# A change to a kernel

A Trainium2 kernel in raw Bass. Each change is traced through the code before it is run; then its result is given, and at the end why.

## The inputs

From the reference program:

~~~python
kernel_name = 'mk_xattn_seq_d2_seqx_r4_e066d5'
~~~

The reference program's inputs, by name, type and shape:

~~~text
x: float32 [8, 256, 512]
ctx_2048: float32 [8, 256, 512]
mask_1x1xSxS2_fc1: float32 [1, 1, 256, 256]
mask_Bx1xSxS2_ff1: float32 [8, 1, 256, 256]
mask_Bx1xSxS2_ff0: float32 [8, 1, 256, 256]
L0_xattn_ln1_s: float32 [512]
L0_xattn_ln1_b: float32 [512]
L0_xattn_w_qkv: float32 [512, 1536]
L0_xattn_b_qkv: float32 [1536]
L0_xattn_w_ao: float32 [512, 512]
L0_xattn_b_ao: float32 [512]
L0_xattn_ln2_s: float32 [512]
L0_xattn_ln2_b: float32 [512]
L0_xattn_w_q: float32 [512, 512]
L0_xattn_b_q: float32 [512]
L0_xattn_w_kv: float32 [512, 1024]
L0_xattn_b_kv: float32 [1024]
L0_xattn_w_co: float32 [512, 512]
L0_xattn_b_co: float32 [512]
L0_xattn_ln3_s: float32 [512]
L0_xattn_ln3_b: float32 [512]
L0_xattn_w1: float32 [512, 2048]
L0_xattn_b1: float32 [2048]
L0_xattn_w2: float32 [2048, 512]
L0_xattn_b2: float32 [512]
L1_xattn_Wq: float32 [512, 512]
L1_xattn_bq: float32 [512]
L1_xattn_Wk: float32 [512, 128]
L1_xattn_bk: float32 [128]
L1_xattn_Wv: float32 [512, 128]
L1_xattn_bv: float32 [128]
L1_xattn_Wo: float32 [512, 512]
L1_xattn_bo: float32 [512]
L1_xattn_gamma: float32 [512]
L1_xattn_beta: float32 [512]
~~~

## The kernel

This version passes the check below. Parts that the changes do not touch are left out, as marked.

~~~python
from collections import namedtuple
from contextlib import ExitStack, contextmanager
import concourse.bass as bass
import numpy as np
from concourse import mybir
F32 = mybir.dt.float32
F32R = mybir.dt.float32r
ALU = mybir.AluOpType
ACT = mybir.ActivationFunctionType
P = 128
BATCHES, TOKENS, D = 8, 256, 512
TOK = TOKENS // P
KT = D // P
# ... lines 14 to 19 stand in the diff
GELU_C, GELU_A = 0.7978845608028654, 0.044715
def at(batch, per, extra=0):
    r, k = batch
    return r * (2 * per) + (k * per + extra)
def wait(eng, sem, value):
    if not isinstance(value, int) or value > 0:
        eng.wait_ge(sem, value)
def passed(eng, sem, value, count):
    wait(eng, sem, value)
    if not isinstance(value, int):
        eng.sem_inc(count, 1)
def nxt(batch):
    return batch[0], batch[1] + 1
def prv(batch):
    return batch[0], batch[1] - 1
# ... lines 35 to 45 left out
def passes(nc, out, stationary, moving, first, last):
    (sh, sl), (mh, ml) = stationary, moving
    nc.tensor.matmul(out, sh, mh, start=first, stop=False)
    nc.tensor.matmul(out, sh, ml, start=False, stop=False)
    return nc.tensor.matmul(out, sl, mh, start=False, stop=last)
def chunks_of(w, high, low, rows, at_col, scale=None):
    n = w.shape[1]
    for k in range(rows // P):
        for c in range(0, n, 512):
# ... lines 55 to 73 stand in the diff
    return vector.rearrange("(a n) -> a n", a=1).broadcast_to([P, n])
def attention_stage(nc, ctx, name, shared, out, *, q_src, weights, biases, norm, mask, mask_kind,
                    enc, heads, kv_heads, first_stage=False):
    x, mean, rstd, stats, ident, banks = (shared[n] for n in ("x", "mean", "rstd", "stats", "ident", "banks"))
# ... lines 78 to 108 stand in the diff
    prob = sb("prob", [P, PROBS, TOK, TOKENS])
    ring = prob[:, :, :, :].rearrange("p s t n -> p s (t n)")
# ... lines 111 to 166 stand in the diff
    block = ctx.enter_context(nc.Block())
# ... lines 168 to 175 stand in the diff
            for b in range(BATCHES):
                sp.dma_start(x[:, TOK * b:TOK * (b + 1), :],
# ... lines 178 to 184 stand in the diff
            src = rows[n] if isinstance(n, int) else rows[bass.ds(n, 1)].rearrange("a p d -> (a p) d")
            sp.dma_start(enc_in[:, :], src).then_inc(s.enc_loaded, 16)
        def load_mask(b):
            n = at(b, 1)
            src = mask[0:1] if mask_kind == "shared" else mask[bass.ds(n, 1)] if not isinstance(n, int) else mask[n:n + 1]
# ... lines 190 to 221 stand in the diff
                load_enc(p, 1)
            for u in order:
                stack(u, p)
        over_batches(sp, step)
    @block.gpsimd
    def _(pool):
        if first_stage:
            nc.gpsimd.memset(ident[:, :], 0.0).then_inc(shared["ident_in"], 1)
            pool.wait_ge(shared["ident_in"], 1)
# ... lines 231 to 246 stand in the diff
            buf = p[1] % mask_bufs
            pool.wait_ge(s.mask_loaded, at(p, 16, 16) if mask_kind != "shared" else 16)
            pool.sem_inc(s.pool_passed, 1)
            a, c = (1.0, -10000.0) if multiply else (0.0, -1.0)
            nc.gpsimd.tensor_scalar(offset[:, buf, :, :], masks[:, buf, :, :], a, c, ALU.subtract,
                                    ALU.mult).then_inc(s.offset_in, 1)
        def bias_x(b):
            wait(pool, s.normed, at(b, TOK, TOK))
            for t in range(TOK):
                tile = x[:, bass.ds(at(b, TOK, t), 1), :] if not isinstance(at(b, 1), int) else x[:, at(b, TOK, t):at(b, TOK, t) + 1, :]
                nc.gpsimd.tensor_tensor(tile, tile, o_bias[:, :].rearrange("p (a d) -> p a d", a=1),
# ... lines 258 to 285 stand in the diff
        act.wait_ge(s.neg_bias, 1)
        def high(j, p):
            u = uses[j]
            bank = proj_bank[j % 2]
            act.wait_ge(s.proj_done, at(p, NP, j + 1))
            if u[0] in ("turn_x", "turn_enc"):
# ... lines 292 to 311 stand in the diff
        def evacuate(u, b):
            act.wait_ge(s.turned, at(b, NU, u + 1))
            if u % QUAD < 2:
# ... lines 315 to 362 stand in the diff
                    src = xn[:, t, :]
                else:
                    pe.wait_ge(s.enc_loaded, at(p, 16 * TOK, 16 * (t + 1)))
# ... lines 366 to 399 stand in the diff
            wait(pe, s.pt_odd if u % 2 else s.pt_even, at(b, NU // 2, u // 2))
            for kt in range(TOK):
                for t in range(TOK):
                    c = kt * TOKENS + t * P
                    ins = nc.tensor.transpose(pt_bank[u % 2][:, c:c + P], prob[:, u % PROBS, t, kt * P:(kt + 1) * P], ident[:, :])
            ins.then_inc(s.turned, 1)
        def times_values(q, b):
            g = q // QPG
            pe.wait_ge(s.pt_even, at(b, NU // 2, 2 * (q + 1)))
            pe.wait_ge(s.pt_odd, at(b, NU // 2, 2 * (q + 1)))
# ... lines 410 to 415 left out
            for kt in range(TOK):
                for i in range(QUAD):
                    u = q * QUAD + i
                    h = head_of(u)
                    if small:
                        c = HD * (1 - q % 2)
                        v = value[:, b[1] % 2, kt, h // REP, c:c + 2 * HD]
                    else:
                        v = value[:, b[1] % 2, kt, h * HD:(h + 1) * HD]
# ... lines 425 to 462 stand in the diff
        if norm:
            if first_stage:
                for i in range(TILES):
                    if i % TOK == 0:
                        dve.wait_ge(s.x_in, 16 * BATCHES)
# ... lines 468 to 479 stand in the diff
        def tile_of(arr, n):
            return arr[:, n:n + 1] if isinstance(n, int) else arr[:, bass.ds(n, 1)]
        def normalise(t, p):
            wait(dve, s.proj_done, at(prv(p), NP, index[("turn_x", 1)] + 1))
            n = at(p, TOK, t)
            src = x[:, n:n + 1, :] if isinstance(n, int) else x[:, bass.ds(n, 1), :]
# ... lines 486 to 488 left out
            else:
                ins = nc.vector.tensor_copy(dst, src)
            ins.then_inc(s.normed, 1)
        def low(j, p):
            u = uses[j]
            bank = proj_bank[j % 2]
# ... lines 495 to 504 stand in the diff
                return
            dve.wait_ge(s.high_done, at(p, NH, highs.index(u) + 1))
            if u[0] in ("turn_x", "turn_enc"):
                c = slice(u[1] * P, (u[1] + 1) * P)
# ... lines 509 to 517 stand in the diff
            ins.then_inc(s.proj_free, 1)
        def add_out(t, b):
            dve.wait_ge(s.out_done, at(b, TOK, t + 1))
# ... lines 521 to 527 stand in the diff
            n = at(b, TOK, t)
            tile = x[:, n, :] if isinstance(n, int) else x[:, bass.ds(n, 1), :]
            st = stats[:, n, :] if isinstance(n, int) else stats[:, bass.ds(n, 1), :]
            nc.vector.bn_stats(st, tile).then_inc(s.stats_done, 1)
# ... lines 532 to 597 stand in the diff
    done = shared["moments_done"]
    for i in range(TILES):
        nc.vector.bn_aggr(moments[:, i, :], stats[:, i, :]).then_inc(done, 1)
    shared["n_moments"] += TILES
    nc.vector.wait_ge(done, shared["n_moments"])
    nc.vector.tensor_copy(mean[:, :], moments[:, :, 0])
    return nc.vector.tensor_scalar(rstd[:, :], moments[:, :, 1], eps, None, ALU.add)
def mlp_stage(nc, ctx, shared, w1, b1, w2, b2, norm):
    x, mean, rstd, stats, ident, banks = (shared[n] for n in ("x", "mean", "rstd", "stats", "ident", "banks"))
    F = w1.shape[1]
    FT = F // P
    PAIRS = FT // 2
    HELD = 4
    def sb(n, shape, dt=F32):
        return ctx.enter_context(nc.sbuf_tensor(f"mlp_{n}", shape, dt))
# ... lines 613 to 615 left out
    xt_hi, xt_lo = sb("xt_hi", [P, KT, TOKENS], F32R), sb("xt_lo", [P, KT, TOKENS], F32R)
    ring = sb("ring", [P, STAGED, 2 * TOKENS])
# ... lines 618 to 621 left out
    hid_bank, out_bank, turn_bank = banks[0:4], [banks[4], banks[7]], banks[5:7]
# ... lines 623 to 627 left out
    chunks = (list(chunks_of(w1, w1_hi, w1_lo, D, 0)) + list(chunks_of(w2, w2_hi, w2_lo, F, 0, 0.5)))
# ... lines 629 to 638 left out
        for dst, src in ((b1_col[:, :], b1.rearrange("(j p) -> p j", p=P)), (b2_row[:, :], row_of(b2, D)),
                         (n_scale[:, :], row_of(norm[0], D)), (n_bias[:, :], row_of(norm[1], D))):
# ... lines 641 to 767 left out
        def normalise(t, p):
            wait(dve, s.turned, at(p, 2))
            n = at(p, TOK, t)
            src = x[:, n:n + 1, :] if isinstance(n, int) else x[:, bass.ds(n, 1), :]
            nc.vector.tensor_scalar(xn[:, t:t + 1, :], src, tile_of(mean, n), tile_of(rstd, n), ALU.subtract,
                                    ALU.mult).then_inc(s.normed, 1)
# ... lines 774 to 801 left out
    scale = ctx.enter_context(nc.sbuf_tensor("last_scale", [P, D], F32))
    bias = ctx.enter_context(nc.sbuf_tensor("last_bias", [P, D], F32))
# ... lines 804 to 841 left out
        before = set(nc.free_semaphores)
# ... lines 843 to 854 left out
def build(nc, a, out):
    with ExitStack() as ctx:
        shared = {"x_dram": a["x"]}
        for n, shape in (("x", [P, TILES, D]), ("mean", [P, TILES]), ("rstd", [P, TILES]),
                         ("stats", [P, TILES, 6]), ("moments", [P, TILES, 2]), ("ident", [P, P])):
            shared[n] = ctx.enter_context(nc.sbuf_tensor(n, shape, F32))
        shared["banks"] = [ctx.enter_context(nc.psum_tensor(f"bank{i}", [P, 512], F32)) for i in range(8)]
        shared["ident_in"] = ctx.enter_context(nc.semaphore("ident_in"))
        shared["moments_done"] = ctx.enter_context(nc.semaphore("moments_done"))
# ... lines 864 to 866 left out
        qkv, bqkv, kv, bkv = L0["w_qkv"], L0["b_qkv"], L0["w_kv"], L0["b_kv"]
# ... lines 868 to 896 left out
    for name, value in inputs.items():
# ... lines 898 to 904 left out
~~~

## The check

Each version is built for the chip and then run in the instruction-level simulator with its race detector on. The run must end, and the outputs must be finite and agree with the reference within bounds. A version can fail by a data race, a semaphore race, a deadlock, NaN or inf, wrong values, a read of memory that it has not written, or a refusal by the build. The simulator fills memory that was never written with NaN and refuses most reads of bytes that still belong to an earlier tile. The race detector takes semaphore waits and drains, with what follows from them, as order. Queue order serves between TensorE's matmuls and transposes, except in the row-tile case below; on another engine it does not order a compute instruction's write after an earlier compute instruction's read, whatever the distance. It also counts as data races, when nothing orders them, two engines on one PSUM bank and 32-partition quadrant, reads included; two matmuls from different row tiles of one tiling mode into one bank and quadrant; and two Pool instructions in which different Q7 cores both read or both write the same 16 partitions, the cores being counted from each operand's start partition. A wait on an engine's compute instruction covers its earlier compute instructions. Most reads of SBUF or PSUM bytes last written under another tensor's name are refused, padding included.

## Change 1, to the kernel above

~~~diff
--- before.py
+++ after.py
@@ -14,6 +14,7 @@
 TILES = BATCHES * TOK
 GROUPS = D // P
 QUAD = 4
+ROWS = 32
 PROBS = 4
 STAGED = 4
 BIG = 3.0e38
@@ -55,19 +56,22 @@
             m = min(512, n - c)
             yield (w[k * P:(k + 1) * P, c:c + m], high[:, k, at_col + c:at_col + c + m],
                    low[:, k, at_col + c:at_col + c + m], scale)
-def load_chunks(sp, chunks, ring, s):
-    for n, (src, _, _, _) in enumerate(chunks):
+def load_chunks(sp, chunks, ring, s, start=0, end=None):
+    for n, (src, _, _, _) in list(enumerate(chunks))[start:end]:
         wait(sp, s.w_split, n - STAGED + 1)
         sp.dma_start(ring[:, n % STAGED, 0:src.shape[1]], src).then_inc(s.w_in[n % STAGED], 16)
-def high_chunks(nc, act, chunks, ring, s):
-    for n, (src, high, _, scale) in enumerate(chunks):
+def landed(ring, n, shape):
+    chunk = ring[:, n % STAGED, 0:int(np.prod(shape[1:]))]
+    return chunk if len(shape) == 2 else chunk.rearrange("p (g c) -> p g c", g=shape[1])
+def high_chunks(nc, act, chunks, ring, s, start=0, end=None):
+    for n, (src, high, _, scale) in list(enumerate(chunks))[start:end]:
         act.wait_ge(s.w_in[n % STAGED], 16 * (n // STAGED + 1))
-        nc.scalar.activation(high, ring[:, n % STAGED, 0:src.shape[1]], ACT.Copy,
+        nc.scalar.activation(high, landed(ring, n, high.shape), ACT.Copy,
                              scale=1.0 if scale is None else scale).then_inc(s.w_high, 1)
-def low_chunks(nc, dve, chunks, ring, s):
-    for n, (src, high, low, scale) in enumerate(chunks):
+def low_chunks(nc, dve, chunks, ring, s, start=0, end=None):
+    for n, (src, high, low, scale) in list(enumerate(chunks))[start:end]:
         dve.wait_ge(s.w_high, n + 1)
-        nc.vector.scalar_tensor_tensor(out=low, in0=ring[:, n % STAGED, 0:src.shape[1]],
+        nc.vector.scalar_tensor_tensor(out=low, in0=landed(ring, n, high.shape),
                                        scalar=1.0 if scale is None else scale, in1=high.bitcast(F32),
                                        op0=ALU.mult, op1=ALU.subtract).then_inc(s.w_split, 1)
 def row_of(vector, n):
@@ -78,31 +82,32 @@
     HD = D // heads
     KVD = kv_heads * HD
     REP = heads // kv_heads
-    K = 3 * HD
+    K = 3 * ROWS
     NU = heads
     NQ = NU // QUAD
     PER_GROUP = P // HD
+    CLASSES = P // ROWS
+    HALF = NU // 2
     QPG = PER_GROUP // QUAD
     QS = -1.0 / float(np.sqrt(HD))
     multiply = mask_kind != "added"
     mask_bufs = 1 if mask_kind == "shared" else 2
     small = HD < 32
     LAG = 3
+    TAIL = LAG + 3
     def sb(n, shape, dt=F32):
         return ctx.enter_context(nc.sbuf_tensor(f"{name}_{n}", shape, dt))
     q_w, k_w, v_w, o_w = weights
     q_b, k_b, v_b, o_b = biases
-    KB = KVD // P
-    cols = {"q": 0, "k": D, "v": D + KVD, "o": D + 2 * KVD}
-    NC = 2 * D + 2 * KVD
+    cols = {"q": 0, "k": D, "o": 2 * D, "v": 3 * D}
+    NC = 3 * D + KVD
     w_hi, w_lo = sb("w_hi", [P, KT, NC], F32R), sb("w_lo", [P, KT, NC], F32R)
     xn = sb("xn", [P, TOK, D])
     enc_in = sb("enc_in", [P, D]) if enc is not None else None
     xt_hi, xt_lo = sb("xt_hi", [P, KT, TOKENS], F32R), sb("xt_lo", [P, KT, TOKENS], F32R)
-    part_hi, part_lo = sb("part_hi", [P, 2, 2, TOKENS], F32R), sb("part_lo", [P, 2, 2, TOKENS], F32R)
-    q_stack = sb("q_stack", [K, heads, TOKENS], F32R)
-    k_bufs = 2 if small else 1
-    k_stack = sb("k_stack", [K, k_bufs, kv_heads, TOKENS], F32R)
+    part_slots = 4 if small else 2
+    part_hi, part_lo = (sb(n, [P, part_slots, 2, TOKENS], F32R) for n in ("part_hi", "part_lo"))
+    q_stack, k_stack = (sb(n, [K, D // ROWS, TOKENS], F32R) for n in ("q_stack", "k_stack"))
     value = sb("value", [P, 2, TOK, kv_heads, 3 * HD]) if small else sb("value", [P, 2, TOK, D])
     masks = sb("masks", [P, mask_bufs, TOK, TOKENS])
     offset = sb("offset", [P, mask_bufs, TOK, TOKENS]) if multiply else masks
@@ -111,56 +116,86 @@
     neg_max, sums, inv = (sb(n, [P, PROBS, TOK]) for n in ("neg_max", "sums", "inv"))
     prob_t = sb("prob_t", [P, 2 * QUAD, TOK, TOKENS])
     ctx_hi, ctx_lo = sb("ctx_hi", [P, GROUPS, TOKENS], F32R), sb("ctx_lo", [P, GROUPS, TOKENS], F32R)
-    q_bias, k_bias = sb("q_bias", [P, GROUPS]), sb("k_bias", [P, KB])
+    q_bias, k_bias = sb("q_bias", [P, GROUPS]), sb("k_bias", [P, GROUPS])
     v_bias, o_bias = sb("v_bias", [P, KVD]), sb("o_bias", [P, D])
     if norm:
         n_scale, n_bias = sb("n_scale", [P, D]), sb("n_bias", [P, D])
     score_bank, pt_bank = banks[0:2], banks[2:4]
     ctx_bank, proj_bank = [banks[4], banks[7]], banks[5:7]
+    def out_bank(t):
+        return proj_bank[(out_at + t) % 2][:, :]
     w_in = [ctx.enter_context(nc.semaphore(f"{name}_w_in{i}")) for i in range(STAGED)]
     stacked = {}
     s = semaphores(nc, ctx, name, """
         const_in w_high w_split x_in neg_bias value_zero stats_in std_in rstd_in
         normed scaled affine enc_loaded mask_loaded offset_in
-        proj_done high_done proj_free scores_done masked maxed exp_done inv_done prob_done
+        proj_done high_done proj_free scores_done masked k_bias_zero weight_zero maxed exp_done inv_done prob_done
         turned pt_even pt_odd pv_done ctx_high ctx_split out_done x_biased out_added stats_done
         sp_passed pool_passed dve_passed""", w_in=w_in, stacked=stacked)
-    uses = []
-    if enc is not None:
-        uses += [("turn_enc", 0), ("turn_enc", 1)]
+    if small:
+        table = [("turn_x", 0, 3, 3, None), ("turn_x", 1, 4, 4, None), ("q", 0, 6, 7, 0), ("q", 1, 8, 9, 1),
+                 ("turn_enc", 0, 10, 10, None), ("turn_enc", 1, 12, 12, None), ("k", 0, 17, 19, 2),
+                 ("k", 1, 21, 23, 3), ("v", 0, 24, 25, None), ("v", 1, 26, 27, None)]
+        out_slots, out_at, ctx_slots = (12, 13, 14, 15), 6, (17, 20, 28, 36)
+    elif enc is not None:
+        table = [("turn_x", 0, 3, 3, None), ("turn_x", 1, 4, 4, None), ("q", 0, 5, 6, 0), ("q", 1, 7, 8, 1),
+                 ("turn_enc", 0, 8, 8, None), ("turn_enc", 1, 9, 9, None), ("k", 0, 10, 11, 0),
+                 ("k", 1, 14, 15, 0), ("v", 0, 16, 17, None), ("v", 1, 18, 19, None)]
+        out_slots, out_at, ctx_slots = (11, 12, 12, 13), 7, (14, 15, 17, 20)
     else:
-        uses += [("turn_x", 0), ("turn_x", 1)]
-    uses += [("v", 0)] if small else [("v", 0), ("v", 1)]
-    uses += [("k", 0)] if small else [("k", 0), ("k", 1)]
-    if enc is not None:
-        uses += [("turn_x", 0), ("turn_x", 1)]
-    uses += [("q", 0), ("q", 1)]
+        table = [("turn_x", 0, 3, 3, None), ("turn_x", 1, 4, 4, None), ("k", 0, 5, 6, 0), ("q", 0, 7, 8, 1),
+                 ("k", 1, 12, 13, 0), ("q", 1, 14, 15, 1), ("v", 0, 16, 17, None), ("v", 1, 18, 19, None)]
+        out_slots, out_at, ctx_slots = (9, 10, 11, 12), 4, (13, 14, 16, 20)
+    uses = [u[:2] for u in table]
+    halves = [u[2:4] for u in table]
+    part_slot = {u[:2]: u[4] for u in table if u[4] is not None}
     NP = len(uses)
     assert NP % 2 == 0
     index = {u: j for j, u in enumerate(uses)}
     highs = [u for u in uses if u[0] != "v"]
     NH = len(highs)
     parts = [u for u in uses if u[0] in "qk"]
+    order = sorted(parts, key=lambda u: (u[1], index[u]))
     stacked.update({u: ctx.enter_context(nc.semaphore(f"{name}_stacked_{u[0]}{u[1]}")) for u in parts})
-    blocks = {u: min(2, KB) if u[0] == "k" else 2 for u in parts}
-    n_dma = {u: 3 * PER_GROUP for u in parts}
-    gap = (NU - 3) / (NP + 1)
-    slot_of = {j: int(3 + (j + 1) * gap) for j in range(NP)}
-    slot_of[NP - 1] = NU + 1
-    SLOTS = NU + LAG + 3
-    def uses_at(t):
-        return [j for j in range(NP) if slot_of[j] == t]
+    N_DMA = 3 * CLASSES
+    N_CONST = 7 if small else 6 if norm else 4
+    def in_slot(t, slot, b, now, before):
+        if slot == t and now:
+            return [b]
+        if slot == t + NU and before:
+            return [prv(b)]
+        return []
+    def halves_at(t, b, project, finish):
+        return [(j, half, p) for p_now in [nxt(b)] for j in range(NP) for half in range(2)
+                for p in in_slot(t, halves[j][half], p_now, project, finish)]
+    def evacuated_at(t, b, project, finish):
+        return [(j, p) for p_now in [nxt(b)] for j in range(NP)
+                for p in in_slot(t, halves[j][1] + (0 if "turn" in uses[j][0] else 1), p_now, project, finish)]
+    def unit_at(t, lag, b, attend, finish):
+        if t >= lag:
+            return [(t - lag, b)] if attend else []
+        return [(t - lag + NU, prv(b))] if finish else []
     def head_of(u):
         if not small:
             return u
         g, r = divmod(u, PER_GROUP)
         return g * PER_GROUP + 2 * (r % QUAD) + r // QUAD
-    def units_before(u):
-        kind, pair = u
-        return 0 if kind == "k" and small else (pair + 1) * 2 * PER_GROUP
-    chunks = []
-    for key, w, sc in (("v", v_w, None), ("k", k_w, None), ("q", q_w, QS), ("o", o_w, None)):
-        chunks += list(chunks_of(w, w_hi, w_lo, D, cols[key], sc))
+    key_order = list(dict.fromkeys(u[0] for u in uses if u[0] in "qkv")) + ["o"]
+    w_of = {"q": q_w, "k": k_w, "v": v_w, "o": o_w}
+    chunks, chunk_end, chunk_start = [], {}, {}
+    for key in key_order:
+        chunk_start[key] = len(chunks)
+        if small and key == "k":
+            for k in range(KT):
+                views = [part[:, k, D:2 * D].rearrange("p (g c) -> p g c", g=kv_heads) for part in (w_hi, w_lo)]
+                for c in (0, 3 * HD):
+                    chunks.append((k_w[k * P:(k + 1) * P, :], views[0][:, :, c:c + HD], views[1][:, :, c:c + HD], None))
+        else:
+            chunks += list(chunks_of(w_of[key], w_hi, w_lo, D, cols[key], QS if key == "q" else None))
+        chunk_end[key] = len(chunks)
+    split_before = {0: [key_order[0]]}
+    for key, nxt_key in zip(key_order, key_order[1:]):
+        split_before.setdefault(index[(key, 0)], []).append(nxt_key)
     def w_part(key, k, a, b):
         c = cols[key]
         return w_hi[:, k, c + a:c + b], w_lo[:, k, c + a:c + b]
@@ -168,8 +203,15 @@
     @block.sync
     def _(sp):
         small_in = [(q_bias[:, :], q_b.rearrange("(j p) -> p j", p=P)),
-                    (k_bias[:, :], k_b.rearrange("(j p) -> p j", p=P)),
                     (v_bias[:, :], row_of(v_b, KVD)), (o_bias[:, :], row_of(o_b, D))]
+        if small:
+            sp.wait_ge(s.k_bias_zero, 1)
+            for half in range(2):
+                for c in (0, 3 * HD):
+                    small_in.append((k_bias[64 * half + c:64 * half + c + HD, :],
+                                     k_b.rearrange("(j g d) -> g d j", g=2, d=HD)[half]))
+        else:
+            small_in.append((k_bias[:, :], k_b.rearrange("(j p) -> p j", p=P)))
         if norm:
             small_in += [(n_scale[:, :], row_of(norm[0], D)), (n_bias[:, :], row_of(norm[1], D))]
         if first_stage:
@@ -178,7 +220,6 @@
                              shared["x_dram"][b].rearrange("(t p) d -> p t d", p=P)).then_inc(s.x_in, 16)
         for dst, src in small_in:
             sp.dma_start(dst, src, allow_slow_non_contiguous=True).then_inc(s.const_in, 16)
-        load_chunks(sp, chunks, ring, s)
         def load_enc(b, t):
             rows = enc.rearrange("b (t p) d -> (b t) p d", p=P)
             n = at(b, TOK, t)
@@ -190,32 +231,37 @@
             sp.dma_start(masks[:, b[1] % mask_bufs, :, :],
                          src.rearrange("a b (t p) n -> p (a b t) n", p=P)).then_inc(s.mask_loaded, 16)
         def stack(u, p):
-            j, slot = index[u], parts.index(u) % 2
-            passed(sp, s.proj_free, at(p, NP, j + 1), s.sp_passed)
-            before = units_before(u)
-            passed(sp, s.scores_done, at(prv(p), NU, before), s.sp_passed)
-            for r in range(PER_GROUP):
+            passed(sp, s.proj_free, at(p, NP, index[u] + 1), s.sp_passed)
+            passed(sp, s.scores_done, at(prv(p), NU, (u[1] + 1) * HALF), s.sp_passed)
+            stack_of = q_stack if u[0] == "q" else k_stack
+            for r in range(CLASSES):
                 for part in range(3):
                     low = part == (1 if u[0] == "q" else 2)
-                    src = (part_lo if low else part_hi)[r * HD:(r + 1) * HD, slot, 0:blocks[u], :]
-                    if u[0] == "q" or not small:
-                        dst = q_stack if u[0] == "q" else k_stack[:, 0]
-                        h = 2 * PER_GROUP * u[1] + r
-                        dst = dst[part * HD:(part + 1) * HD, h:h + PER_GROUP * (blocks[u] - 1) + 1:PER_GROUP, :]
-                    else:
-                        dst = k_stack[part * HD:(part + 1) * HD, p[1] % 2, r:r + 1, :]
+                    src = (part_lo if low else part_hi)[r * ROWS:(r + 1) * ROWS, part_slot[u], :, :]
+                    g = 2 * CLASSES * u[1] + r
+                    dst = stack_of[part * ROWS:(part + 1) * ROWS, g:g + CLASSES + 1:CLASSES, :]
                     sp.dma_start(dst.bitcast(F32), src.bitcast(F32)).then_inc(s.stacked[u], 16)
         def step(b, attend, project, finish):
             if not project:
                 return
             p = nxt(b)
-            order = parts if small else [("k", 0), ("q", 0), ("k", 1), ("q", 1)]
+            if not attend:
+                load_mask(p)
+                if enc is not None:
+                    load_enc(p, 0)
+                load_chunks(sp, chunks, ring, s, 0, chunk_end[key_order[1]])
+                if enc is not None:
+                    sp.wait_ge(s.proj_done, index[("turn_enc", 0)] + 1)
+                    load_enc(p, 1)
+                load_chunks(sp, chunks, ring, s, chunk_end[key_order[1]], None)
+                for u in order:
+                    stack(u, p)
+                return
             if enc is not None:
                 passed(sp, s.proj_done, at(prv(p), NP, index[("turn_enc", 1)] + 1), s.sp_passed)
                 load_enc(p, 0)
-            if mask_kind != "shared" or not attend:
-                if attend:
-                    passed(sp, s.maxed, at(b, NU, 0), s.sp_passed)
+            if mask_kind != "shared":
+                passed(sp, s.maxed, at(b, NU, 0), s.sp_passed)
                 load_mask(p)
             if enc is not None:
                 passed(sp, s.proj_done, at(p, NP, index[("turn_enc", 0)] + 1), s.sp_passed)
@@ -231,16 +277,18 @@
             nc.gpsimd.affine_select(out=ident[:, :], in_=ident[:, :], compare_op=ALU.not_equal, fill=1.0,
                                     base=0, pattern=[[-1, P]], channel_multiplier=1).then_inc(shared["ident_in"], 1)
         if small:
+            nc.gpsimd.memset(k_bias[:, :], 0.0).then_inc(s.k_bias_zero, 1)
+            nc.gpsimd.memset(w_hi[:, :, D:2 * D].bitcast(F32), 0.0).then_inc(s.weight_zero, 1)
+            nc.gpsimd.memset(w_lo[:, :, D:2 * D].bitcast(F32), 0.0).then_inc(s.weight_zero, 1)
             nc.gpsimd.memset(value[:, :, :, :, :], 0.0).then_inc(s.value_zero, 1)
-        pool.wait_ge(s.const_in, 16 * (6 if norm else 4))
+        pool.wait_ge(s.const_in, 16 * N_CONST)
         nc.gpsimd.tensor_scalar(q_bias[:, :], q_bias[:, :], QS, None, ALU.mult).then_inc(s.neg_bias, 1)
-        def affine(p):
-            if not norm:
-                return
-            for t in range(TOK):
+        def affine(p, i):
+            t = i // 2
+            if i % 2 == 0:
                 pool.wait_ge(s.normed, at(p, TOK, t + 1))
                 nc.gpsimd.tensor_tensor(xn[:, t, :], xn[:, t, :], n_scale[:, :], ALU.mult).then_inc(s.scaled, 1)
-            for t in range(TOK):
+            else:
                 pool.wait_ge(s.scaled, at(p, TOK, t + 1))
                 nc.gpsimd.tensor_tensor(xn[:, t, :], xn[:, t, :], n_bias[:, :], ALU.add).then_inc(s.affine, 1)
         def offsets(p):
@@ -258,28 +306,29 @@
                                         ALU.add).then_inc(s.x_biased, 1)
         def step(b, attend, project, finish):
             p = nxt(b)
-            if not attend:
-                if project:
-                    offsets(p)
-                    affine(p)
-                return
-            for t in range(SLOTS):
-                if 1 <= t <= NU:
-                    u = t - 1
-                    pool.wait_ge(s.inv_done, at(b, NU, u + 1))
+            if not attend and project:
+                if norm:
+                    for i in range(2 * TOK):
+                        affine(p, i)
+                offsets(p)
+            for t in range(NU if attend else 1):
+                for u, ub in unit_at(t, 1, b, attend, finish):
+                    pool.wait_ge(s.inv_done, at(ub, NU, u + 1))
                     pr = prob[:, u % PROBS, :, :]
                     nc.gpsimd.tensor_tensor(pr, pr, inv[:, u % PROBS, :].rearrange("p (t a) -> p t a", a=1)
                                             .broadcast_to([P, TOK, TOKENS]), ALU.mult).then_inc(s.prob_done, 1)
-                if t == 1 and project:
-                    affine(p)
-                if t == 4 and project and mask_kind != "shared":
+                if norm and attend and project and t < 2 * TOK:
+                    affine(p, t)
+                if t == 5 and project and mask_kind != "shared":
                     offsets(p)
-                if t == 6:
+                if t == 8:
                     bias_x(b)
         over_batches(pool, step)
     @block.scalar
     def _(act):
-        high_chunks(nc, act, chunks, ring, s)
+        if small:
+            act.wait_ge(s.weight_zero, 2)
+        high_chunks(nc, act, chunks, ring, s, 0, chunk_end[key_order[0]])
         if norm:
             act.wait_ge(s.stats_in, 1)
             nc.scalar.activation(rstd[:, :], rstd[:, :], ACT.Sqrt).then_inc(s.std_in, 1)
@@ -292,20 +341,12 @@
                 nc.scalar.activation(xt_hi[:, :, u[1] * P:(u[1] + 1) * P], bank[:, :].rearrange("p (k t) -> p k t", k=KT),
                                      ACT.Copy).then_inc(s.high_done, 1)
                 return
-            i = parts.index(u)
-            slot = i % 2
-            if i >= 2:
-                v = parts[i - 2]
-                wait(act, s.stacked[v], at(p, 16 * n_dma[v], 16 * n_dma[v]))
-            else:
-                v = parts[len(parts) - 2 + i] if len(parts) % 2 == 0 else None
-                if v is None:
-                    for v in parts:
-                        wait(act, s.stacked[v], at(prv(p), 16 * n_dma[v], 16 * n_dma[v]))
-                else:
-                    wait(act, s.stacked[v], at(prv(p), 16 * n_dma[v], 16 * n_dma[v]))
+            slot = part_slot[u]
+            same = [v for v in parts if part_slot[v] == slot]
+            v = same[same.index(u) - 1]
+            wait(act, s.stacked[v], at(p if index[v] < index[u] else prv(p), 16 * N_DMA, 16 * N_DMA))
             bias = q_bias if u[0] == "q" else k_bias
-            for m in range(blocks[u]):
+            for m in range(2):
                 ins = nc.scalar.activation(part_hi[:, slot, m, :], bank[:, m * TOKENS:(m + 1) * TOKENS], ACT.Identity,
                                            bias=bias[:, 2 * u[1] + m:2 * u[1] + m + 1])
             ins.then_inc(s.high_done, 1)
@@ -315,48 +356,52 @@
                 wait(act, s.pv_done, at(b, NQ, u // QUAD - 1))
             nc.scalar.activation(prob_t[:, u % (2 * QUAD), :, :].rearrange("p t n -> p (t n)"), pt_bank[u % 2][:, :],
                                  ACT.Copy).then_inc(s.pt_odd if u % 2 else s.pt_even, 1)
+        def exponentials(u, b):
+            act.wait_ge(s.maxed, at(b, NU, u + 1))
+            for h in range(TOK):
+                pr = prob[:, u % PROBS, h, :]
+                ins = nc.scalar.activation(pr, pr, ACT.Exp, bias=neg_max[:, u % PROBS, h:h + 1], scale=-1.0,
+                                           accum_out=sums[:, u % PROBS, h:h + 1])
+            ins.then_inc(s.exp_done, 1)
+        def context_high(g, b):
+            act.wait_ge(s.pv_done, at(b, NQ, (g + 1) * QPG))
+            wait(act, s.out_done, at(b, TOK))
+            nc.scalar.activation(ctx_hi[:, g, :], ctx_bank[g % 2][:, 0:TOKENS], ACT.Copy).then_inc(s.ctx_high, 1)
         def step(b, attend, project, finish):
-            p = nxt(b)
-            if not attend:
-                if project:
-                    for j in range(NP):
-                        if uses[j] in highs:
-                            high(j, p)
+            if not attend and project:
+                for j in range(NP):
+                    for key in split_before.get(j, [])[1 if j == 0 else 0:]:
+                        high_chunks(nc, act, chunks, ring, s, chunk_start[key], chunk_end[key])
+                    if uses[j] in highs:
+                        high(j, nxt(b))
                 return
-            for t in range(SLOTS + 1):
-                if project:
-                    for j in uses_at(t - 1):
-                        if uses[j] in highs:
-                            high(j, p)
-                u = t - LAG
-                if 0 <= u < NU and (not small or u % 2 == 0):
-                    evacuate(u, b)
-                if t < NU:
-                    act.wait_ge(s.maxed, at(b, NU, t + 1))
-                    for h in range(TOK):
-                        pr = prob[:, t % PROBS, h, :]
-                        ins = nc.scalar.activation(pr, pr, ACT.Exp, bias=neg_max[:, t % PROBS, h:h + 1], scale=-1.0,
-                                                   accum_out=sums[:, t % PROBS, h:h + 1])
-                    ins.then_inc(s.exp_done, 1)
-                q = (t - 8) // QUAD if t >= 8 and (t - 8) % QUAD == 0 else None
-                if q is not None and q < NQ and (q + 1) % QPG == 0:
-                    g = q // QPG
-                    act.wait_ge(s.pv_done, at(b, NQ, q + 1))
-                    wait(act, s.out_done, at(b, TOK))
-                    nc.scalar.activation(ctx_hi[:, g, :], ctx_bank[g % 2][:, 0:TOKENS], ACT.Copy).then_inc(s.ctx_high, 1)
+            for t in range(NU if attend else TAIL):
+                for u, ub in unit_at(t, LAG, b, attend, finish):
+                    if not small or u % 2 == 0:
+                        evacuate(u, ub)
+                if attend:
+                    exponentials(t, b)
+                for j, p in evacuated_at(t, b, project, finish and attend):
+                    if uses[j] in highs:
+                        high(j, p)
+                for g in range(GROUPS):
+                    for gb in in_slot(t, ctx_slots[g], b, attend, finish):
+                        context_high(g, gb)
         over_batches(act, step)
     @block.tensor
     def _(pe):
-        pe.wait_ge(s.w_split, len(chunks))
         if first_stage:
             pe.wait_ge(shared["ident_in"], 2)
-        def project_use(j, p):
+        def project_use(j, half, p):
             u = uses[j]
             bank = proj_bank[j % 2]
-            wait(pe, s.proj_free, at(p, NP, j - 1))
-            if j < 2:
-                wait(pe, s.out_added, at(prv(p), TOK, j + 1 - TOK))
+            if half == 0:
+                wait(pe, s.proj_free, at(p, NP, j - 1))
+                if out_at <= j < out_at + TOK:
+                    wait(pe, s.out_added, at(prv(prv(p)), TOK, j - out_at + 1))
             if u[0] in ("turn_x", "turn_enc"):
+                if half == 1:
+                    return
                 t = u[1]
                 if u[0] == "turn_x":
                     pe.wait_ge(s.affine if norm else s.normed, at(p, TOK, t + 1))
@@ -366,34 +411,36 @@
                     src = enc_in[:, :]
                 for k in range(KT):
                     ins = nc.tensor.transpose(bank[:, k * P:(k + 1) * P], src[:, k * P:(k + 1) * P], ident[:, :])
-            elif u[0] == "v":
-                pe.wait_ge(s.proj_free, at(p, NP, j if small or u[1] == 0 else j - 1))
-                for t in (range(TOK) if small else [u[1]]):
-                    for k in range(KT):
-                        rows = xt_hi[:, k, t * P:(t + 1) * P], xt_lo[:, k, t * P:(t + 1) * P]
-                        c = t * KVD if small else 0
-                        ins = passes(nc, bank[:, c:c + KVD], rows, w_part("v", k, 0, KVD), k == 0, k == KT - 1)
+                ins.then_inc(s.proj_done, 1)
+                return
+            if half == 0:
+                turned = index[("turn_enc" if enc is not None and u[0] in "kv" else "turn_x", 1)]
+                pe.wait_ge(s.proj_free, at(p, NP, turned + 1))
+                if isinstance(p[0], int) and p == (0, 0):
+                    pe.wait_ge(s.w_split, chunk_end[u[0]])
+            if u[0] == "v":
+                for k in range(half * KT // 2, (half + 1) * KT // 2):
+                    rows = xt_hi[:, k, u[1] * P:(u[1] + 1) * P], xt_lo[:, k, u[1] * P:(u[1] + 1) * P]
+                    ins = passes(nc, bank[:, 0:KVD], rows, w_part("v", k, 0, KVD), k == 0, k == KT - 1)
             else:
-                if u[0] == "q" and u[1] == 0:
-                    pe.wait_ge(s.proj_free, at(p, NP, index[("turn_x", 1)] + 1))
-                for m in range(blocks[u]):
-                    c = (2 * u[1] + m) * P
-                    for k in range(KT):
-                        ins = passes(nc, bank[:, m * TOKENS:(m + 1) * TOKENS], w_part(u[0], k, c, c + P),
-                                     (xt_hi[:, k, :], xt_lo[:, k, :]), k == 0, k == KT - 1)
-            ins.then_inc(s.proj_done, 1)
+                c = (2 * u[1] + half) * P
+                for k in range(KT):
+                    ins = passes(nc, bank[:, half * TOKENS:(half + 1) * TOKENS], w_part(u[0], k, c, c + P),
+                                 (xt_hi[:, k, :], xt_lo[:, k, :]), k == 0, k == KT - 1)
+            if half == 1:
+                ins.then_inc(s.proj_done, 1)
         def scores(u, b):
             h = head_of(u)
             wait(pe, s.masked if multiply else s.maxed, at(b, NU, u - 1))
-            if u % (2 * PER_GROUP) == 0:
-                pair = u // (2 * PER_GROUP)
-                v = ("q", pair)
-                pe.wait_ge(s.stacked[v], at(b, 16 * n_dma[v], 16 * n_dma[v]))
-                v = ("k", 0 if small else pair)
-                pe.wait_ge(s.stacked[v], at(b, 16 * n_dma[v], 16 * n_dma[v]))
+            if u % HALF == 0:
+                for key in "qk":
+                    pe.wait_ge(s.stacked[(key, u // HALF)], at(b, 16 * N_DMA, 16 * N_DMA))
+            q_group = h * HD // ROWS
+            k_group = h // REP * 2 + h % 2 if small else h
             for t in range(TOK):
-                ins = nc.tensor.matmul(score_bank[u % 2][:, t * TOKENS:(t + 1) * TOKENS], q_stack[:, h, t * P:(t + 1) * P],
-                                       k_stack[:, b[1] % k_bufs, h // REP, :], start=True, stop=True)
+                ins = nc.tensor.matmul(score_bank[u % 2][:, t * TOKENS:(t + 1) * TOKENS],
+                                       q_stack[:, q_group, t * P:(t + 1) * P], k_stack[:, k_group, :],
+                                       start=True, stop=True)
             ins.then_inc(s.scores_done, 1)
         def turn(u, b):
             pe.wait_ge(s.prob_done, at(b, NU, u + 1))
@@ -425,38 +472,44 @@
                     ins = nc.tensor.matmul(ctx_bank[g % 2][32 * i:32 * i + 32, 0:TOKENS], v, prob_t[:, u % (2 * QUAD), kt, :],
                                            start=first and kt == 0, stop=last and kt == TOK - 1)
             ins.then_inc(s.pv_done, 1)
-        def project_out(t, b, last_projected, projected_between):
-            if t == 0:
-                pe.wait_ge(s.ctx_split, at(b, GROUPS, GROUPS))
-            wait(pe, s.proj_free, at(last_projected, NP, NP + t - 1))
-            if not projected_between:
-                wait(pe, s.out_added, at(b, TOK, t + 1 - TOK))
-            for k in range(KT):
+        def project_out(t, half, b, p, projecting):
+            if half == 0:
+                if t == 0:
+                    pe.wait_ge(s.ctx_split, at(b, GROUPS, GROUPS))
+                    if not projecting:
+                        pe.wait_ge(s.proj_free, NP * BATCHES)
+                if projecting:
+                    pe.wait_ge(s.proj_free, at(p, NP, out_at - 1 + t))
+                else:
+                    wait(pe, s.out_added, at(b, TOK, t + 1 - TOK))
+            for k in range(half * KT // 2, (half + 1) * KT // 2):
                 rows = ctx_hi[:, k, t * P:(t + 1) * P], ctx_lo[:, k, t * P:(t + 1) * P]
-                ins = passes(nc, proj_bank[t][:, :], rows, w_part("o", k, 0, D), k == 0, k == KT - 1)
-            ins.then_inc(s.out_done, 1)
+                ins = passes(nc, out_bank(t), rows, w_part("o", k, 0, D), k == 0, k == KT - 1)
+            if half == 1:
+                ins.then_inc(s.out_done, 1)
         def step(b, attend, project, finish):
-            p = nxt(b)
+            if not attend and project:
+                for j in range(NP):
+                    for half in range(2):
+                        project_use(j, half, nxt(b))
+                pe.wait_ge(s.w_split, len(chunks))
+                return
+            for t in range(NU if attend else TAIL):
+                if attend:
+                    scores(t, b)
+                for u, ub in unit_at(t, LAG, b, attend, finish):
+                    turn(u, ub)
+                for q in range(NQ):
+                    for qb in in_slot(t, LAG + QUAD * (q + 1), b, attend, finish):
+                        times_values(q, qb)
+                for i, slot in enumerate(out_slots):
+                    if slot == t and finish and attend:
+                        project_out(i // 2, i % 2, prv(b), nxt(b), project)
+                for j, half, p in halves_at(t, b, project, finish and attend):
+                    project_use(j, half, p)
             if not attend:
-                if project:
-                    for j in range(NP):
-                        project_use(j, p)
-                if finish:
-                    for t in range(TOK):
-                        project_out(t, prv(b), prv(b), False)
-                return
-            for t in range(SLOTS):
-                if t < NU:
-                    scores(t, b)
-                if 0 <= t - LAG < NU:
-                    turn(t - LAG, b)
-                if t >= 7 and (t - 7) % QUAD == 0 and (t - 7) // QUAD < NQ:
-                    times_values((t - 7) // QUAD, b)
-                if finish and t in (1, 2):
-                    project_out(t - 1, prv(b), b, True)
-                if project:
-                    for j in uses_at(t):
-                        project_use(j, p)
+                for i in range(2 * TOK):
+                    project_out(i // 2, i % 2, prv(b), None, False)
         over_batches(pe, step)
     @block.vector
     def _(dve):
@@ -468,12 +521,12 @@
                     nc.vector.bn_stats(stats[:, i, :], x[:, i, :]).then_inc(s.stats_done, 1)
                 dve.wait_ge(s.stats_done, TILES)
             aggregate(nc, shared, 1e-5).then_inc(s.stats_in, 1)
-        low_chunks(nc, dve, chunks, ring, s)
+        low_chunks(nc, dve, chunks, ring, s, 0, chunk_end[key_order[0]])
         if norm:
             dve.wait_ge(s.std_in, 1)
             nc.vector.reciprocal(rstd[:, :], rstd[:, :]).then_inc(s.rstd_in, 1)
             dve.wait_ge(s.rstd_in, 1)
-        dve.wait_ge(s.const_in, 16 * (6 if norm else 4))
+        dve.wait_ge(s.const_in, 16 * N_CONST)
         dve.wait_ge(s.neg_bias, 1)
         if small:
             dve.wait_ge(s.value_zero, 1)
@@ -495,10 +548,9 @@
             if u[0] == "v":
                 dve.wait_ge(s.proj_done, at(p, NP, j + 1))
                 if small:
-                    for t in range(TOK):
-                        ins = nc.vector.tensor_tensor(value[:, p[1] % 2, t, :, HD:2 * HD],
-                                                      bank[:, t * KVD:(t + 1) * KVD].rearrange("p (h d) -> p h d", d=HD),
-                                                      v_bias[:, :].rearrange("p (h d) -> p h d", d=HD), ALU.add)
+                    ins = nc.vector.tensor_tensor(value[:, p[1] % 2, u[1], :, HD:2 * HD],
+                                                  bank[:, 0:KVD].rearrange("p (h d) -> p h d", d=HD),
+                                                  v_bias[:, :].rearrange("p (h d) -> p h d", d=HD), ALU.add)
                 else:
                     ins = nc.vector.tensor_tensor(value[:, p[1] % 2, u[1], :], bank[:, :], v_bias[:, :], ALU.add)
                 ins.then_inc(s.proj_free, 1)
@@ -509,9 +561,9 @@
                 nc.vector.tensor_tensor(xt_lo[:, :, c], bank[:, :].rearrange("p (k t) -> p k t", k=KT),
                                         xt_hi[:, :, c].bitcast(F32), ALU.subtract).then_inc(s.proj_free, 1)
                 return
-            slot = parts.index(u) % 2
+            slot = part_slot[u]
             bias = q_bias if u[0] == "q" else k_bias
-            for m in range(blocks[u]):
+            for m in range(2):
                 ins = nc.vector.scalar_tensor_tensor(out=part_lo[:, slot, m, :], in0=bank[:, m * TOKENS:(m + 1) * TOKENS],
                                                      scalar=bias[:, 2 * u[1] + m:2 * u[1] + m + 1],
                                                      in1=part_hi[:, slot, m, :].bitcast(F32), op0=ALU.add, op1=ALU.subtract)
@@ -521,7 +573,7 @@
             dve.wait_ge(s.x_biased, at(b, TOK, t + 1))
             n = at(b, TOK, t)
             tile = x[:, n:n + 1, :] if isinstance(n, int) else x[:, bass.ds(n, 1), :]
-            nc.vector.tensor_tensor(tile, proj_bank[t][:, :].rearrange("p (a d) -> p a d", a=1), tile,
+            nc.vector.tensor_tensor(tile, out_bank(t).rearrange("p (a d) -> p a d", a=1), tile,
                                     ALU.add).then_inc(s.out_added, 1)
         def take_stats(t, b):
             dve.wait_ge(s.out_added, at(b, TOK, t + 1))
@@ -532,66 +584,71 @@
         def reciprocals(u, b):
             dve.wait_ge(s.exp_done, at(b, NU, u + 1))
             nc.vector.reciprocal(inv[:, u % PROBS, :], sums[:, u % PROBS, :]).then_inc(s.inv_done, 1)
+        def mask_and_max(t, b):
+            buf = b[1] % mask_bufs
+            if multiply:
+                dve.wait_ge(s.masked, at(b, NU, t + 1))
+            dve.sem_inc(s.dve_passed, 1)
+            for h in range(TOK):
+                src = prob[:, t % PROBS, h, :] if multiply else score_bank[t % 2][:, h * TOKENS:(h + 1) * TOKENS]
+                ins = nc.vector.tensor_tensor_reduce(out=prob[:, t % PROBS, h, :], in0=src, in1=offset[:, buf, h, :],
+                                                     scale=1.0, scalar=BIG, op0=ALU.add, op1=ALU.min,
+                                                     accum_out=neg_max[:, t % PROBS, h:h + 1])
+            ins.then_inc(s.maxed, 1)
+        def evacuate(u, b):
+            dve.wait_ge(s.turned, at(b, NU, u + 1))
+            if u % QUAD < 2:
+                wait(dve, s.pv_done, at(b, NQ, u // QUAD - 1))
+            nc.vector.tensor_copy(prob_t[:, u % (2 * QUAD), :, :].rearrange("p t n -> p (t n)"),
+                                  pt_bank[1][:, :]).then_inc(s.pt_odd, 1)
+        def context_low(g, b):
+            dve.wait_ge(s.ctx_high, at(b, GROUPS, g + 1))
+            nc.vector.tensor_tensor(ctx_lo[:, g, :], ctx_bank[g % 2][:, 0:TOKENS], ctx_hi[:, g, :].bitcast(F32),
+                                    ALU.subtract).then_inc(s.ctx_split, 1)
         def step(b, attend, project, finish):
-            p = nxt(b)
-            if not attend:
-                if project:
-                    for t in range(TOK):
-                        normalise(t, p)
-                    for j in range(NP):
-                        low(j, p)
-                if finish:
-                    for t in range(TOK):
-                        add_out(t, prv(b))
-                    for t in range(TOK):
-                        take_stats(t, prv(b))
+            if not attend and project:
+                for t in range(TOK):
+                    normalise(t, nxt(b))
+                for j in range(NP):
+                    for key in split_before.get(j, [])[1 if j == 0 else 0:]:
+                        low_chunks(nc, dve, chunks, ring, s, chunk_start[key], chunk_end[key])
+                    low(j, nxt(b))
                 return
-            for t in range(SLOTS + 1):
-                buf = b[1] % mask_bufs
-                if t < NU:
+            for t in range(NU if attend else TAIL):
+                if attend:
                     dve.wait_ge(s.scores_done, at(b, NU, t + 1))
                     wait(dve, s.turned, at(b, NU, t + 1 - PROBS))
                     if t == 0:
                         dve.wait_ge(s.offset_in, 1 if mask_kind == "shared" else at(b, 1, 1))
                     if multiply:
                         nc.vector.tensor_tensor(prob[:, t % PROBS, :, :].rearrange("p t n -> p (t n)"), score_bank[t % 2][:, :],
-                                                masks[:, buf, :, :].rearrange("p t n -> p (t n)"), ALU.mult).then_inc(s.masked, 1)
-                if multiply and 1 <= t <= NU:
-                    reciprocals(t - 1, b)
-                if t < NU:
-                    if multiply:
-                        dve.wait_ge(s.masked, at(b, NU, t + 1))
-                    dve.sem_inc(s.dve_passed, 1)
-                    for h in range(TOK):
-                        src = prob[:, t % PROBS, h, :] if multiply else score_bank[t % 2][:, h * TOKENS:(h + 1) * TOKENS]
-                        ins = nc.vector.tensor_tensor_reduce(out=prob[:, t % PROBS, h, :], in0=src, in1=offset[:, buf, h, :],
-                                                             scale=1.0, scalar=BIG, op0=ALU.add, op1=ALU.min,
-                                                             accum_out=neg_max[:, t % PROBS, h:h + 1])
-                    ins.then_inc(s.maxed, 1)
-                if not multiply and 1 <= t <= NU:
-                    reciprocals(t - 1, b)
-                u = t - LAG
-                if small and 0 <= u < NU and u % 2 == 1:
-                    dve.wait_ge(s.turned, at(b, NU, u + 1))
-                    if u % QUAD < 2:
-                        wait(dve, s.pv_done, at(b, NQ, u // QUAD - 1))
-                    nc.vector.tensor_copy(prob_t[:, u % (2 * QUAD), :, :].rearrange("p t n -> p (t n)"),
-                                          pt_bank[1][:, :]).then_inc(s.pt_odd, 1)
-                if project and t < TOK:
-                    normalise(t, p)
-                if finish and t in (2, 3):
-                    add_out(t - 2, prv(b))
-                if finish and t in (3, 4):
-                    take_stats(t - 3, prv(b))
-                if project:
-                    for j in uses_at(t - 1):
-                        low(j, p)
-                q = (t - 8) // QUAD if t >= 8 and (t - 8) % QUAD == 0 else None
-                if q is not None and q < NQ and (q + 1) % QPG == 0:
-                    g = q // QPG
-                    dve.wait_ge(s.ctx_high, at(b, GROUPS, g + 1))
-                    nc.vector.tensor_tensor(ctx_lo[:, g, :], ctx_bank[g % 2][:, 0:TOKENS], ctx_hi[:, g, :].bitcast(F32),
-                                            ALU.subtract).then_inc(s.ctx_split, 1)
+                                                masks[:, b[1] % mask_bufs, :, :].rearrange("p t n -> p (t n)"),
+                                                ALU.mult).then_inc(s.masked, 1)
+                for u, ub in unit_at(t, 1, b, attend, finish):
+                    reciprocals(u, ub)
+                if attend:
+                    mask_and_max(t, b)
+                for u, ub in unit_at(t, LAG, b, attend, finish):
+                    if small and u % 2 == 1:
+                        evacuate(u, ub)
+                if project and attend and t < TOK:
+                    normalise(t, nxt(b))
+                if finish and attend:
+                    for i in range(TOK):
+                        if t == out_slots[2 * i + 1] + 1:
+                            add_out(i, prv(b))
+                        if t == out_slots[2 * i + 1] + 2:
+                            take_stats(i, prv(b))
+                for j, p in evacuated_at(t, b, project, finish and attend):
+                    low(j, p)
+                for g in range(GROUPS):
+                    for gb in in_slot(t, ctx_slots[g], b, attend, finish):
+                        context_low(g, gb)
+            if not attend:
+                for t in range(TOK):
+                    add_out(t, prv(b))
+                for t in range(TOK):
+                    take_stats(t, prv(b))
         over_batches(dve, step)
 def aggregate(nc, shared, eps):
     stats, moments, mean, rstd = (shared[n] for n in ("stats", "moments", "mean", "rstd"))
~~~

### Trace

1. Inventory, in diff order.
- `ROWS = 32`. The chunk loaders take `start`/`end`, and `landed` gives a 3-D ring view.
- `K = 96`. New `HALF`, `CLASSES` and `TAIL = 6`; new weight columns, with NC = 3D+KVD; 4 or 2 `part` slots; `q_stack`/`k_stack` become [96, 16, 256].
- `k_bias` is [P, 4]. New `out_bank`, `k_bias_zero`, `weight_zero`. Slot tables replace `slot_of`.
- `N_DMA = 12`, `N_CONST`, `in_slot`, `halves_at`, `evacuated_at`, `unit_at`, chunk order by key.
- SP: `k_bias` DMAs, prologue order, `stack`. Pool: memsets, affine in slots. ACT, PE and DVE: tail units and late projections run in the next step. `proj_done`/`proj_free` counts keep their form.

2. Space. Small stage: w 53248, xn 4096, enc_in 2048, xt 8192, part 16384, stacks 32768, value 6144, masks and offset at most 8192, prob 8192, prob_t 16384, ctx 8192, row biases 2560, x 32768, at most 4096 for norm, about 1300 of small tensors. That is at most about 204600 bytes, against about 208 KiB usable. The other stage keeps NC = 2048 and its sizes, so it does not grow.

3. Small-head K layout. HD = 16 and kv_heads = 8 give 64 columns per kv head, filled at 0:16 and 48:64 and zero elsewhere. `k_group = h // REP * 2 + h % 2`: even h meets data in rows 0:16, odd h in rows 16:32. The q group `h * HD // ROWS` holds even and odd heads in the same halves. h = 5: q group 2, k group 3, rows 16:32. Correct. Zeroed bytes come first: `act.wait_ge(s.weight_zero, 2)`, and DVE follows through `w_high`.

4. Constants. Small without norm: 3+4 = 7 DMAs, which is `N_CONST`. Small with norm would make 9; the call sites are left out, so nothing rests on this.

5. Prologue deadlock? Without enc the keys are k, q, v, o. SP's last o chunk, n = 15, waits `w_split` 12. DVE reaches 12 before `low(("q",0))` at j = 3. ACT's wait for `stacked[("k",0)]` stands at j = 4, so SP is already free to stack. With enc, v is split before j = 6, where `k0` waits for `stacked[("q",0)]`. With small heads no slot is shared. No cycle.

6. Stacks. Use (key, 1), r = 3: g = 11, slice 11:16:4 gives groups 11 and 15, in range. SP waits `scores_done` at (u[1]+1)*HALF, and scores at u = 0 and u = HALF wait for both stacks at 192 per batch. Closed by those waits.

7. Tail of a batch. At t = 0..2 `turn` takes units NU-3..NU-1 of the previous batch. DVE at t = 1 waits `turned` through unit NU-3, whose prob slot it overwrites. `times_values` slot NU+3 runs at t = 3, and ctx slot NU+4 at t = 4. All lie inside `TAIL`.

8. Output banks, small: out 0 starts at slot 12 in bank index 0 after `proj_free` 5 (j = 4 freed). Out 1 waits 6. `k0` waits `out_added` 1, `k1` waits 2. Consistent.

9. Late v projection, non-small stage. `QPG = PER_GROUP // QUAD` must be at least 1, and HD is not below 32, so HD = 32 and NU = 16. Both non-small tables have v0 at (16, 17) and v1 at (18, 19), so these run in the next step at t = 0..3. Does anything overtake v1?

Without enc, NP = 8, v1 is j = 7, bank `proj_bank[1]`. Take step b with project and finish true, p = b+1. At t = 3 `halves_at` walks j upward: turn_x0 (j = 0, batch p) comes first, then v1 half 1 (batch b). Turn_x0 waits `proj_free` at 8p-1, which means v0 is freed; its bank is index 0. Its evacuation writes xt columns 0:128 while v1 reads 128:256, so xt is not damaged.

10. Count at t = 3. ACT's `high(turn_x0)` waits `proj_done` 8p+1, which needs both v1 and turn_x0. DVE then runs `low(turn_x0)`. Frees so far: everything through v0 is 8p-1, plus turn_x0 gives 8p. V1 is not freed.

11. At t = 4 PE reaches turn_x1, j = 1, also `proj_bank[1]`. Its gate is `wait(pe, s.proj_free, at(p, NP, j - 1))`, which is 8p. Turn_x0's increment has met it in v1's place. The `out_at` clause does not apply to j = 1, and the affine wait concerns only `xn`. So the four transposes overwrite the whole bank holding v1's product.

12. Could DVE already have read v1? `evacuated_at` gives v1 slot 19+1 = 20, so t = 4, and turn_x1 slot 4, also t = 4. The list goes by j: `low(turn_x1)` stands before `low(v1)`. `low(turn_x1)` waits `high_done`, which waits `proj_done` 8p+2, so the transposes are finished. Only then does `value[:, p[1] % 2, u[1], :]` receive `bank + v_bias`, from the bank that holds x transposed. This is forced on every schedule. The enc table repeats it: NP = 10, v1 is j = 9 (odd), same slots.

13. Is it reported as a race? V1's matmuls and the transposes are both TensorE instructions, and the Trainium skill's PSUM page has their writes land in issue order. The transposes precede DVE's read through `proj_done` and `high_done`. The next writer of bank index 1, j = 3, waits 8p+2, which includes `low(v1)`. Every access is ordered. `proj_free` increments all come from DVE and `proj_done` from PE, in one order each, so no semaphore race appears.

14. Does value reach attention? Scores(7) waits for mask work of unit 5 (DVE t = 5), after `low(v1)` at t = 4, and `times_values(0)` at t = 7 follows. It reads the bad token tile 1. Batch 0's v comes from the prologue and is right. In the last attending step project is false, so batch 7 is right too; batches 1..6 are wrong. The data are transposed normalised activations plus a bias: finite, not NaN.

15. Other places. Small stage: v1 ends at slot 27 and is freed at 28, below NU = 32, so no overtaking. PSUM groups split over two halves keep their own bank. Pool's `offsets` at t = 5 follows SP's wait on `maxed`.

16. Weighing. The certain fault is steps 11–12: v1's bank is overwritten before evacuation, because the free count is met by a use of the next batch. No hang, race or refusal was found on the printed lines. The run should end with finite outputs that disagree with the reference.

Verdict before the run: it gives wrong values (chance of passing: 5 in 100).

### Result

The version deadlocked.

~~~text
DeadlockException: Deadlock detected!
simulate(): machine quiescent with 17 timeline(s) still parked — deadlock:
  core 0 I-4157: parked on SemWait { wait: SyncWait { sync_type: semaphore, id: 170, ant_name: Some("cross_proj_free"), wait_mode: sem_ge_imm, wait_value: Some(17), wait_reg: None }, receive_overhead_ns: 0 }
  core 0 I-4475: parked on SemWait { wait: SyncWait { sync_type: semaphore, id: 177, ant_name: Some("cross_inv_done"), wait_mode: sem_ge_imm, wait_value: Some(9), wait_reg: None }, receive_overhead_ns: 35 }
  core 0 I-4845: parked on SemWait { wait: SyncWait { sync_type: semaphore, id: 175, ant_name: Some("cross_maxed"), wait_mode: sem_ge_imm, wait_value: Some(10), wait_reg: None }, receive_overhead_ns: 8 }
[cut]
~~~

## Trying a fix

NP = 10 and HALF = 8 fit `cross` on the enc table. SP waits `proj_free` 17 to stack `("k",0)`; Pool waits `inv_done` 9 and ACT `maxed` 10, both in slot 9. DVE's own line is cut. The table evacuates `turn_enc0` (j = 4) in slot 8, but q1 (j = 3), halves (7, 8), in slot 9. In slot 8 DVE's `low(turn_enc0)` wants `high_done` 8+5 = 13; ACT has given 12. The missing one is `high(q1)`, behind `exponentials(9)`, which needs DVE's slot 9. Evacuation must follow j, across batches too: steps 9 to 12 show v1 breaking it in both non-small tables. q1 a slot earlier and earlier v halves restore it, keeping the counts and `turn_enc` slots.

~~~diff
--- before.py
+++ after.py
@@ -139,11 +139,11 @@
         out_slots, out_at, ctx_slots = (12, 13, 14, 15), 6, (17, 20, 28, 36)
     elif enc is not None:
-        table = [("turn_x", 0, 3, 3, None), ("turn_x", 1, 4, 4, None), ("q", 0, 5, 6, 0), ("q", 1, 7, 8, 1),
+        table = [("turn_x", 0, 3, 3, None), ("turn_x", 1, 4, 4, None), ("q", 0, 5, 6, 0), ("q", 1, 6, 7, 1),
                  ("turn_enc", 0, 8, 8, None), ("turn_enc", 1, 9, 9, None), ("k", 0, 10, 11, 0),
-                 ("k", 1, 14, 15, 0), ("v", 0, 16, 17, None), ("v", 1, 18, 19, None)]
+                 ("k", 1, 14, 15, 0), ("v", 0, 15, 16, None), ("v", 1, 16, 17, None)]
         out_slots, out_at, ctx_slots = (11, 12, 12, 13), 7, (14, 15, 17, 20)
     else:
         table = [("turn_x", 0, 3, 3, None), ("turn_x", 1, 4, 4, None), ("k", 0, 5, 6, 0), ("q", 0, 7, 8, 1),
-                 ("k", 1, 12, 13, 0), ("q", 1, 14, 15, 1), ("v", 0, 16, 17, None), ("v", 1, 18, 19, None)]
+                 ("k", 1, 12, 13, 0), ("q", 1, 14, 15, 1), ("v", 0, 15, 16, None), ("v", 1, 16, 17, None)]
         out_slots, out_at, ctx_slots = (9, 10, 11, 12), 4, (13, 14, 16, 20)
     uses = [u[:2] for u in table]
~~~

The enc evacuations become 3, 4, 7, 8, 8, 9, 12, 16, 17, 18; without enc they end 14, 16, 17, 18. All precede the next `turn_x0` at 19, so every `proj_free` count names its own use. PE now waits at t = 0 for the use before v0, whose evacuation in that slot needs only PE work issued earlier. Space and counts stay. A hidden fault in the small stage or in left-out lines remains the main risk. Chance of passing: 77 in 100.

The patched version passed the check.

The run confirms that the three table lines end the deadlock; it tested neither the q1 line nor the two v lines alone, and the patched version was not run on a chip. The patch cures the fault by restoring index order. It gives up some of the spread: v0 now shares slot 15 with the end of k1 or q1, and v1 starts in slot 16 beside v0. The printed small table already leaves in order.

## Why change 1 failed

The deciding rule comes from the code: a wait on a running count names a use only while the increments come in the order of `uses`, so an engine whose program takes them in another order can wait for an increment that stands behind its own later work.

Before the change, ACT and DVE both evacuated with `uses_at(t - 1)`, and `slot_of` never falls as j grows, so counts followed order.

A chip would hang too, since the hang page of the Trainium skill lists unsatisfiable semaphore waits as a cause.

The trace in hindsight. Step 16's "No hang, race or refusal was found" overlooked the hang, and its forecast of finite outputs was wrong, as was the verdict of wrong values. Step 5 tested only the prologue, where both engines walk j in order, and step 12 said of the enc table only that it "repeats" the v1 case. For the non-small tables the trace took leaving slots only for v1, v0 and the `turn_x` uses; no step listed them all for the steady loop. The enc table gives 3, 4, 7, 9, 8, 9, 12, 16, 18, 20, and the 9 before 8, set against `highs.index(u) + 1`, shows the cycle.

The v1 overwrite of steps 9 to 12 holds by the code, but no run shows its values, since the deadlock ended the run. In `cross` the hang comes in slot 8 of the first attending step, before any v1 of a later batch is projected. The patched version does not have it: v1 at (16, 17) leaves at 18, which is t = 2 of the next step, before the following batch's `turn_x` 0 at t = 3.

To carry over. When projections are scheduled by slot tables and waits count their increments by index, compute every leaving slot and check that it never falls in `uses` order. Within a batch a tie keeps the leaving order, because the engines walk j upward; at the wrap, as long as in a tie the lower j goes first, the last use must leave in an earlier slot than the next batch's first.
